# A change to a kernel

A Trainium2 kernel in raw Bass. Each change is traced through the code before it is run; then its result is given, and at the end why.

## The inputs

From the reference program:

~~~python
kernel_name = 'mk_conv_preact_d2_conv_nchw256_r4_79ef8e'
~~~

The reference program's inputs, by name, type and shape:

~~~text
x: float32 [8, 64, 16, 16]
L0_conv_Wq: float32 [64, 64]
L0_conv_Wk: float32 [64, 64]
L0_conv_Wv: float32 [64, 64]
L0_conv_off_w: float32 [144, 64, 3, 3]
L0_conv_off_b: float32 [144]
L0_conv_attn_w: float32 [72, 64, 3, 3]
L0_conv_attn_b: float32 [72]
L0_conv_Wo: float32 [64, 64]
L1_conv_p1_w: float32 [32, 64, 3, 3]
L1_conv_p1_b: float32 [32]
L1_conv_p2_w: float32 [32, 64, 3, 3]
L1_conv_p2_b: float32 [32]
L1_conv_p_w: float32 [64, 32, 3, 3]
L1_conv_p_gn_g: float32 [64]
L1_conv_p_gn_b: float32 [64]
L1_conv_c1_w: float32 [64, 64, 1, 1]
L1_conv_gn1_g: float32 [64]
L1_conv_gn1_b: float32 [64]
L1_conv_c2_w: float32 [64, 64, 3, 3]
L1_conv_c2_b: float32 [64]
~~~

## The kernel

This version passes the check below. Parts that the changes do not touch are left out, as marked.

~~~python
from contextlib import ExitStack
import numpy as np
import concourse.bass as bass
from concourse import mybir
ALU = mybir.AluOpType
ACT = mybir.ActivationFunctionType
F32 = mybir.dt.float32
F32R = mybir.dt.float32r
I32 = mybir.dt.int32
AX_X = mybir.AxisListType.X
N, C, H, W = 8, 64, 16, 16
HEADS, KS = 8, 3
K2 = KS * KS
HD = C // HEADS
CD = 32
P = 128
HALF = N // 2
DUO = 2
HW = H * W
PW = W + 2
NCH = 3 * K2 * HEADS
KHW = K2 * HEADS * W
EPS = 1e-5
LO_ROW = 32
STEP = 0.5 * (W - 1) * (2.0 / W)
CHUNKS = ((0, 2), (2, 4), (6, 4), (10, 4), (14, 2))
NC = len(CHUNKS)
XM = 4
CKM = K2 * XM * HEADS
CXM = XM * HEADS
CVM = XM * C
CONV_BANKS = ((1,), (0, 1), (0, 1), (0, 1), (0,))
WIN = 2
ND = 2 * WIN + 1
PADX = W - 1
VW = W + 2 * PADX
FULL = 2 * (W - 1) + 1
DYS = (0, -1, 1, -2, 2)
STEPS_X = ((-2, 4), (-2, 4), (-2, 4), (-1, 2), (-1, 2))
BASES = (-2, -2, -2, -1, -1)
STEP0 = (0, 4, 8, 12, 14)
BASE0 = 16
CELLS = 21
GROUPS = ((0, 8, 2), (8, 16, 5))
APPLY = ((0,), (1,), (2,), (3, 4))
TERMS = (4, 4, 4, 4, 5)
VCOLS = W + 3
PIECES = (0, 5, VCOLS)
RANGES = ((0, 5), (5, 10), (10, PW))
DVE_IMAGES = (N, N // 2, N)
LOW_TAPS = (0, 5, K2)
BEFORE = (0, 1, 2, 0, 0)
BETWEEN = (3, 2, 2, 0, 0)
WARM_LOAD, WARM_START, WARM_CHUNK = 11, 26, (0, 0, 0, 16, 10)
WARM_IN = (5, 4, 0)
PARTS = 3
G0, G_IN, G_C1, G_P, NORMS = 0, 1, 3, 5, 7
C_GB = 0
C_GD = C_GB + P
C_RAMP = C_GD + P
C_ID = C_RAMP + 2 * W - 1
NCONST = C_ID + P
def shape_constants():
    c = np.zeros((P, NCONST), np.float32)
    i = np.arange(P)
    c[i, C_ID + i] = 1
    same_group = (i[:, None] % C) // 2 == (i[None, :] % C) // 2
    c[:, C_GB:C_GB + P] = 0.5 * (same_group & (i[:, None] // C == i[None, :] // C))
    c[:, C_GD:C_GD + P] = c[:, C_GB:C_GB + P] * np.where(i[:, None] == i[None, :], 1, -1)
    c[:, C_RAMP:C_RAMP + 2 * W - 1] = np.arange(1 - W, W)
    return c
def build(nc, x, consts, w_off, w_v, off_bias, w_o, w12, b12, wp, wc1, wc2, vecs, out):
    with ExitStack() as ctx:
        def sb(name, shape, dt=F32):
            return ctx.enter_context(nc.sbuf_tensor(name, shape, dt))
        def sem(name):
            return ctx.enter_context(nc.semaphore(name))
        cst = sb("cst", [P, NCONST])
        x_b = sb("x_b", [P, HALF, HW])
        w12_s = sb("w12_s", [P, K2, C])
        wc1_s = sb("wc1_s", [P, C])
        wc2_s = sb("wc2_s", [P, K2, C])
        wp_s = sb("wp_s", [P, K2, 2, C])
        w_v_s = sb("w_v_s", [P, C])
        bias_s = sb("bias_s", [P, NCH])
        bias_r = sb("bias_r", [P, NCH], F32R)
        ones_r = sb("ones_r", [P, P], F32R)
        u = sb("u", [P, 3 * K2, W, HEADS])
        mod = sb("mod", [P, K2, W, HEADS])
        dist = sb("dist", [P, 2 * CKM])
        hat = sb("hat", [P, 2, ND, 2 * CKM])
        prod = sb("prod", [P, CELLS * CKM])
        cell_t = sb("cell_t", [P, 4, P])
        cell = sb("cell", [P, ND, CXM])
        vd = sb("vd", [P, ND, 2, VCOLS, C])
        part = sb("part", [P, PARTS, ND, CVM])
        comb_t = sb("comb_t", [P, W // 2, P])
        w_o_s = sb("w_o_s", [P, C])
        edge = sb("edge", [P, CKM])
        vmin = sb("vmin", [P, NC])
        vfar_sum = sb("vfar_sum", [P, NC])
        vflag = sb("vflag", [P, 2, NC])
        vtotal = sb("vtotal", [1, 1])
        vcount = sb("vcount", [1, 1], I32)
        ones = sb("ones", [P, 1])
        warm = sb("warm", [P, 1])
        pow_out = sb("pow_out", [P, 1])
        v, dv = vd[:, :, 0], vd[:, :, 1]
        lo_rows = slice(0, C)
        vfar = part[:, :, :, :].rearrange("p b d s -> p (b d s)")[:, 0:VW * C].rearrange("p (x c) -> p x c", c=C)
        fmove = sb("fmove", [P, 1])
        fcell = sb("fcell", [P, W * HEADS])
        hat_flat = hat[:, :, :, :].rearrange("p b d s -> p (b d s)")
        fdist = hat_flat[:, 0:2 * KHW].rearrange("p (a k q) -> p a k q", a=2, k=K2)
        fprod = hat_flat[:, 2 * KHW:3 * KHW].rearrange("p (k q) -> p k q", k=K2)
        fpart = hat_flat[:, 3 * KHW:3 * KHW + W * C].rearrange("p (x c) -> p x c", c=C)
        far_sum = prod[:, 0:W * C].rearrange("p (x c) -> p x c", c=C)
        far_t = prod[:, W * C:2 * W * C].rearrange("p (j q) -> p j q", q=P)
        vec_s = sb("vec_s", [P, 5])
        b12_s = sb("b12_s", [P, 1])
        bn = sb("bn", [P, NORMS, HALF, 6])
        mv = sb("mv", [P, NORMS, HALF, 2])
        sq = sb("sq", [P, NORMS, N])
        ab = sb("ab", [P, NORMS, 4, N])
        half_pow = sb("half_pow", [P, N])
        x1 = sb("x1", [P, HALF, HW])
        neg_b = sb("neg_b", [P, 1])
        w_raw = prod[0:C, 0:K2 * NCH].rearrange("p (t q) -> p t q", q=NCH)
        with ExitStack() as conv_scope:
            def conv_sb(name, shape, dt=F32R):
                return conv_scope.enter_context(nc.sbuf_tensor(name, shape, dt))
            g_t = conv_sb("g_t", [C, PW, PW, N], F32)
            g_pair = conv_sb("g_pair", [P, PW, PW, N])
            g_cross = conv_sb("g_cross", [P, PW, PW, N])
            w_pair = conv_sb("w_pair", [P, 2 * KS, NCH])
            w_v_pair = conv_sb("w_v_pair", [P, C])
            w_v_cross = conv_sb("w_v_cross", [P, C])
            w_cross = conv_sb("w_cross", [P, K2, NCH])
        g1 = sb("g1", [P, HALF, PW, PW])
        keep = sb("keep", [C, DUO * HW])
        r12, maxima = (v[lo_rows, i].rearrange("p x c -> p (x c)")[:, 0:HALF * HW].rearrange(
            "p (b r q) -> p b r q", b=2, r=2) for i in range(2))
        pooled = sb("pooled", [P, 2, PW, PW])
        c_aff = x_b
        pre = comb_t[:, :, :].rearrange("p j q -> p (j q)").rearrange("p (n q) -> p n q", q=HW)
        g2 = sb("g2", [P, HALF, PW, PW])
        u_flat = u[:, :, :, :].rearrange("p k x h -> p (k x h)")
        res, x1_b = (u_flat[:, i * HALF * HW:(i + 1) * HALF * HW].rearrange("p (n q) -> p n q", q=HW)
                     for i in range(2))
        psum = ctx.enter_context(nc.psum_tensor("bank", [P, 8, 512], F32))
        bank = [psum[:, i, :] for i in range(8)]
        comb_bank, cell_bank, y0_banks = bank[4], bank[5], bank[6:8]
        ld_x = [sem(f"ld_x{i}") for i in range(2)]
        ld_gb = sem("ld_gb")
        ld_cst = sem("ld_cst")
        pow_warm = sem("pow_warm")
        ld_w0 = [sem(f"ld_w0_{i}") for i in range(4)]
        ld_w12, ld_wp, ld_vec, ld_c = sem("ld_w12"), sem("ld_wp"), sem("ld_vec"), sem("ld_c")
        zeroed = sem("zeroed")
        bias_zero = sem("bias_zero")
        v_zero = sem("v_zero")
        w_high = sem("w_high")
        w_pair_ready = sem("w_pair_ready")
        w_split = sem("w_split")
        bias_high = sem("bias_high")
        bias_low = sem("bias_low")
        g_normed = sem("g_normed")
        g_shifted = sem("g_shifted")
        w_v_ready = sem("w_v_ready")
        g_high = sem("g_high")
        g_low = sem("g_low")
        g_copied = sem("g_copied")
        step = sem("step")
        stats_in = sem("stats_in")
        stats_ps = sem("stats_ps")
        var_ready = sem("var_ready")
        rstd_ready = sem("rstd_ready")
# ... lines 178 to 183 left out
        dv_ready = sem("dv_ready")
        moved = [[sem(f"moved{i}_{k}") for i in range(ND)] for k in range(2)]
        base_steps = sem("base_steps")
        off_ps = sem("off_ps")
# ... lines 188 to 196 left out
        part_ready = sem("part_ready")
        part_used = sem("part_used")
        flag_in = sem("flag_in")
        flag_ps = sem("flag_ps")
        flag_sb = sem("flag_sb")
        comb_ts = sem("comb_ts")
        y0_ps = sem("y0_ps")
# ... lines 204 to 232 left out
        v_dram = nc.dram_tensor("v_rows", [P + 2 * (H - 1) * N, W * C], F32, kind="Internal").ap()
# ... lines 234 to 236 left out
        lo, hi = slice(0, C), slice(C, P)
        def inner(tile, n0, n, part=slice(0, P)):
            return tile[part, n0:n0 + n, 1:H + 1, 1:W + 1]
        def rows_cols(ap):
            return ap.rearrange("p (y x) -> p y x", x=W)
        def group_stats(s):
            b, q = {G0: (7, 0), G_IN: (5, 0), G_IN + 1: (4, 0), G_C1: (2, HW), G_C1 + 1: (6, HW), G_P: (0, HW),
                    G_P + 1: (4, HW)}[s]
            return bank[b][:, q:q + 3 * HALF]
        def cell_blocks(c, g):
            q0, q1, _ = GROUPS[g]
            cols = (q1 - q0) * CHUNKS[c][1] * HEADS
            n = -(-cols // P)
            return n, cols // n, 2 * g, bank[(2, 3)[g]]
        def group_ps(c, g):
            q0, q1, _ = GROUPS[g]
            n = (q1 - q0) * CHUNKS[c][1] * HEADS
            return bank[3][:, 2 * P:2 * P + n] if g else cell_bank[:, 0:n]
        def cells_ps(c, i):
            cx = CHUNKS[c][1] * HEADS
            g = 0 if STEP0[i] < GROUPS[0][1] else 1
            q = STEP0[i] - GROUPS[g][0]
            return group_ps(c, g)[:, q * cx:(q + STEPS_X[i][1]) * cx]
        def base_sums(c, engine, queue):
            cx = CHUNKS[c][1] * HEADS
            taps = prod[:, 0:K2 * CELLS * cx].rearrange("p (k s) -> p k s", k=K2)[:, :, BASE0 * cx:CELLS * cx]
            done = 4 * c
            engine.tensor_tensor(taps[:, 0:4], taps[:, 0:4], taps[:, 4:8], ALU.add).then_inc(base_steps, 1)
            queue.wait_ge(base_steps, done + 1)
            engine.tensor_tensor(taps[:, 0:2], taps[:, 0:2], taps[:, 2:4], ALU.add).then_inc(base_steps, 1)
            queue.wait_ge(base_steps, done + 2)
            engine.tensor_tensor(taps[:, 0], taps[:, 0], taps[:, 1], ALU.add).then_inc(base_steps, 1)
            queue.wait_ge(base_steps, done + 3)
            engine.tensor_tensor(cell[:, :, 0:cx], taps[:, 0].rearrange("p (q s) -> p q s", s=cx),
                                 taps[:, 8].rearrange("p (q s) -> p q s", s=cx), ALU.add).then_inc(base_steps, 1)
        R12_BANK, C1_BANK, P_BANK, OUT_BANK = (0, 4), (2, 6), (0, 4), (2, 6)
        def pair_banks(b):
            return psum[:, b:b + 2, 0:HW]
        @block.sync
        def _(sp):
# ... lines 277 to 290 left out
            def row_parts(i):
                d = DYS[i] * N
                return (slice(0, P - d), slice(d, P)) if d > 0 else (slice(-d, P), slice(0, P + d))
            sp.wait_ge(v_zero, 2)
            sp.wait_ge(dv_zero, 1)
            for k, copied in enumerate((1, 4)):
                sp.wait_ge(v_ready, copied)
                sp.wait_ge(dv_ready, k + 1)
                for i in range(1, ND):
                    dst, src = row_parts(i)
                    at = BASES[i] - BASES[0]
# ... lines 302 to 309 left out
            for half in range(2):
                for k in range(2):
                    rows = slice(half * C + k * CD, half * C + (k + 1) * CD)
                    sp.dma_start(wp_s[rows, :, k, :], wp).then_inc(ld_wp, 16)
            sp.wait_ge(flag_sb, 1)
            count = sp.value_load(vcount[0:1, 0:1], min_val=0, max_val=2 * NC * P)
            with sp.If(count > 0):
                sp.wait_ge(far_row_done, 1)
# ... lines 318 to 334 left out
        def _(pool):
# ... lines 336 to 346 left out
            def rstd(s, cols):
                pool.wait_ge(var_ready, s + 1)
                nc.gpsimd.tensor_tensor(ab[:, s, 2, 0:cols], ab[:, s, 1, 0:cols], half_pow[:, 0:cols],
                                        ALU.pow).then_inc(rstd_ready, 1)
            rstd(G0, HALF)
            def borders_and_mask():
                pool.wait_ge(off_ps, NC)
                nc.gpsimd.memset(keep[:, :], 1.0).then_inc(keep_ready, 1)
                pool.wait_ge(keep_ready, 1)
                nc.gpsimd.memset(keep[:, :].rearrange("p (r i) -> p r i", i=W)[:, :, W - 1:W], 0.0)
                for padded in (g1, pooled, g2):
                    last = nc.gpsimd.memset(padded[:, :, :, :], 0.0)
                last.then_inc(borders, 1)
# ... lines 360 to 367 left out
            for c in range(NC):
                pool.wait_ge(prod_ready, ND * (c + 1))
                if c:
                    pool.wait_ge(part_ready, ND * c)
                base_sums(c, nc.gpsimd, pool)
                if c == NC - 2:
# ... lines 374 to 376 left out
        def image_parts(n, r):
            rows, m = (lo, hi)[n // HALF], n % HALF
            xa, xb = max(RANGES[r][0], 1), min(RANGES[r][1], W + 1)
            return (g_t[:, xa:xb, 1:H + 1, n].rearrange("p x y -> p y x"),
                    rows_cols(x_b[rows, m, :])[:, :, xa - 1:xb - 1],
                    ab[rows, G0, 2, m:m + 1], ab[rows, G0, 3, m:m + 1])
        @block.scalar
        def _(act):
# ... lines 385 to 401 left out
            def normalised(r):
                act.wait_ge(g_zero, 1)
                act.wait_ge(norm_ready, 1)
                for n in range(DVE_IMAGES[r], N):
                    to, image, scale, shift = image_parts(n, r)
                    nc.scalar.activation(to, image, ACT.Identity, bias=shift, scale=scale).then_inc(g_ready, 1)
            def copy_high(r):
                act.wait_ge(g_normed, r + 1)
                from_act = sum(N - n for n in DVE_IMAGES[0:r + 1])
                if from_act:
                    act.wait_ge(g_ready, from_act)
                xa, xb = RANGES[r]
                xl = max(xa, 1)
                nc.scalar.activation(g_pair[hi, xl - 1:xb - 1], g_t[:, xl:xb], ACT.Copy).then_inc(g_shifted, 1)
                nc.scalar.activation(g_cross[hi, xa:xb], g_t[:, xa:xb], ACT.Copy).then_inc(g_copied, 1)
            copy_high(0)
            normalised(1)
            copy_high(1)
            def copy_values(half):
                act.wait_ge(v_zero, 2)
                act.wait_ge(v_ps, half + 1)
                for b in range(2 * half, 2 * half + 2):
                    nc.scalar.activation(v[:, 0, 2 + 4 * b:2 + 4 * (b + 1), :],
                                         bank[4 + b][:, :].rearrange("p (x q) -> p x q", q=P)[:, :, 0:C],
                                         ACT.Copy).then_inc(v_ready, 1)
# ... lines 427 to 440 left out
            def sizes(c):
                w = CHUNKS[c][1]
                return w, K2 * w * HEADS
            def functions(c, part, i):
                w, ck = sizes(c)
                return hat[:, c % 2, i, part * ck:(part + 1) * ck].rearrange("p (k x h) -> p k x h", x=w, h=HEADS)
            def displacement(c, part):
                x0, w = CHUNKS[c]
                return u[:, part * K2:(part + 1) * K2, x0:x0 + w, :]
            def sizes_and_modulation(c):
                x0, w = CHUNKS[c]
                xs = slice(x0, x0 + w)
                act.wait_ge(u_ready, c + 1)
                nc.scalar.activation(mod[:, :, xs, :], u[:, 2 * K2:, xs, :], ACT.Sigmoid).then_inc(mod_ready, 1)
                nc.scalar.activation(dist[:, 0:2 * K2 * w * HEADS].rearrange("p (k x h) -> p k x h", x=w, h=HEADS),
                                     u[:, 0:2 * K2, xs, :], ACT.Abs, scale=STEP).then_inc(dist_done, 1)
                if c >= 2:
                    act.wait_ge(prod_ready, ND * (c - 1))
            def row_distances(c):
                for i in range(1, ND):
                    nc.scalar.activation(functions(c, 1, i), displacement(c, 1), ACT.Abs, bias=-float(DYS[i]),
                                         scale=STEP).then_inc(dist_done, 1)
            def short_of(c):
                for i in range(1, ND):
                    nc.scalar.activation(functions(c, 0, i), displacement(c, 0), ACT.Relu, bias=float(i - 2),
                                         scale=-STEP).then_inc(dist_done, 1)
            def row_hats(c):
                _, ck = sizes(c)
                act.wait_ge(dist_done, (2 * ND - 1) * c + ND)
                nc.scalar.activation(hat[:, c % 2, 0, 0:2 * ck], dist[:, 0:2 * ck], ACT.Relu, bias=1.0, scale=-1.0)
                nc.scalar.activation(hat[:, c % 2, 1:ND, ck:2 * ck], hat[:, c % 2, 1:ND, ck:2 * ck], ACT.Relu,
                                     bias=1.0, scale=-1.0).then_inc(hat_ready, 1)
            def steps_x(c):
                _, ck = sizes(c)
                act.wait_ge(dist_done, (2 * ND - 1) * (c + 1))
                nc.scalar.activation(hat[:, c % 2, 1:ND, 0:ck], hat[:, c % 2, 1:ND, 0:ck], ACT.Relu,
                                     bias=1.0, scale=-1.0).then_inc(hat_ready, 1)
                nc.scalar.activation(dist[:, 0:2 * ck], dist[:, 0:2 * ck], ACT.Relu, bias=-float(WIN),
                                     accum_out=vfar_sum[:, c:c + 1]).then_inc(far_test, 1)
            def copy_sums(c, g):
                n, size, b0, bank_ps = cell_blocks(c, g)
                act.wait_ge(tap_ps, len(GROUPS) * c + g + 1)
                if c:
                    act.wait_ge(cell_ps, len(GROUPS) * (c - 1) + g + 1)
                nc.scalar.activation(cell_t[0:size, b0:b0 + n, :],
                                     bank_ps[0:size, 0:n * P].rearrange("p (b q) -> p b q", q=P),
                                     ACT.Copy).then_inc(cell_ts, 1)
            def evacuate(c):
                x0, w = CHUNKS[c]
                act.wait_ge(part_used, ND * (c + 1))
                nc.scalar.activation(comb_t[:, x0 // 2:(x0 + w) // 2, :],
                                     comb_bank[:, 0:w * C].rearrange("p (j q) -> p j q", q=P),
                                     ACT.Copy).then_inc(comb_ts, 1)
# ... lines 494 to 520 left out
            def branches(g):
                act.wait_ge(r12_ps, g + 1)
                both = pair_banks(R12_BANK[g])
                if g:
                    act.wait_ge(scanned, 1)
                nc.scalar.activation(r12[:, 1], both[hi], ACT.Relu, bias=b12_s[hi, 0:1]).then_inc(r12_ready, 1)
                if g:
                    act.wait_ge(scanned, 2)
                nc.scalar.activation(r12[:, 0].rearrange("p r (x y) -> p r y x", y=H),
                                     both[lo].rearrange("p r (y x) -> p r y x", x=W), ACT.Relu,
                                     bias=b12_s[lo, 0:1]).then_inc(r12_ready, 1)
            def affine_c(g):
                act.wait_ge(norm_ready, g + 2)
                for r in range(2):
                    last = nc.scalar.activation(c_aff[:, DUO * g + r, :], pair_banks(C1_BANK[g])[:, r],
                                                ACT.Identity, bias=ab[:, G_C1 + g, 3, r:r + 1],
                                                scale=ab[:, G_C1 + g, 2, r:r + 1])
                last.then_inc(caff_ready, 1)
            def second_input(g):
                n = DUO * g
                act.wait_ge(pre_ready, n + 1)
                nc.scalar.activation(inner(g2, n, 1)[:, 0], rows_cols(pre[:, n, :]), ACT.Relu,
                                     bias=ab[:, G_P + g, 3, 0:1]).then_inc(g2_ready, 1)
# ... lines 544 to 557 left out
        def _(ve):
            steps = [0]
            def tick(ins):
                steps[0] += 1
                ins.then_inc(step, 1)
                return steps[0]
            def link(ins):
                ve.wait_ge(step, tick(ins))
            def norm_stats(s, views, loads=()):
                cols = len(views)
                for n, view in enumerate(views):
                    if loads and n % 2 == 0:
                        ve.wait_ge(loads[n // 2], 32)
                    last = nc.vector.bn_stats(bn[:, s, n, :], view)
                link(last)
                for n in range(cols):
                    last = nc.vector.bn_aggr(mv[:, s, n, :], bn[:, s, n, :])
                last.then_inc(stats_in, 1)
            def group_variance(s, cols=DUO):
                ve.wait_ge(stats_ps, s + 1)
                stat = group_stats(s)
                means, apart = stat[:, 0:2 * cols].rearrange("p (n t) -> p t n", t=2), stat[:, 2 * cols:3 * cols]
                link(nc.vector.tensor_copy(sq[:, s, 0:cols], apart))
                link(nc.vector.tensor_tensor(sq[:, s, 0:cols], apart, sq[:, s, 0:cols], ALU.mult))
                nc.vector.scalar_tensor_tensor(ab[:, s, 1, 0:cols], means[:, 1], EPS, sq[:, s, 0:cols],
                                               ALU.add, ALU.add).then_inc(var_ready, 1)
                link(nc.vector.tensor_copy(ab[:, s, 0, 0:cols], means[:, 0]))
            def affine(s, cols, gamma=None, beta=None, extra=None):
                ve.wait_ge(rstd_ready, s + 1)
                scale, shift = ab[:, s, 2, 0:cols], ab[:, s, 3, 0:cols]
                if gamma is not None:
                    link(nc.vector.tensor_scalar(scale, scale, gamma, None, ALU.mult))
                ins = nc.vector.scalar_tensor_tensor(shift, ab[:, s, 0, 0:cols], -1.0, scale, ALU.mult, ALU.mult)
                if beta is not None:
                    link(ins)
                    ins = nc.vector.tensor_scalar(shift, shift, beta, extra, ALU.add, ALU.add)
                ins.then_inc(norm_ready, 1)
            def far_displacements():
                def wait(n):
                    ve.wait_ge(far, n)
                def run(base, steps):
                    for j, ins in enumerate(steps):
                        ins().then_inc(far, 1)
                        wait(base + j + 1)
                    ve.sem_inc(far_runs, 1)
                    return base + len(steps)
# ... lines 604 to 606 left out
                def hat_steps(a, src, i):
                    t = fdist[:, a]
                    ramp = cst[:, bass.ds(C_RAMP + i, 1)]
                    return [lambda: nc.vector.tensor_copy(fmove[:, :], ramp),
                            lambda: nc.vector.tensor_scalar(t, src, STEP, fmove[:, 0:1], ALU.mult, ALU.subtract),
                            lambda: nc.vector.scalar_tensor_tensor(t, t, -1.0, t, ALU.mult, ALU.min),
                            lambda: nc.vector.tensor_scalar(t, t, 1.0, 0.0, ALU.add, ALU.max)]
                def row_steps(i):
                    return hat_steps(1, uy, i) + [
                        lambda: nc.vector.tensor_tensor(fdist[:, 1], fdist[:, 1], m, ALU.mult)]
                def cell_steps(i):
                    return hat_steps(0, ux, i) + [
                        lambda: nc.vector.tensor_tensor(fprod, fdist[:, 0], fdist[:, 1], ALU.mult),
                        lambda: nc.vector.tensor_reduce(fcell[:, :], fprod.rearrange("p k q -> p q k"),
                                                        AX_X, ALU.add),
                        lambda: nc.vector.tensor_tensor(
                            fpart.rearrange("p x (h e) -> p (x h) e", e=HD),
                            vfar[:, bass.ds(i, W), :].rearrange("p x (h e) -> p (x h) e", e=HD),
                            fcell[:, :].unsqueeze(2).to_broadcast([P, W * HEADS, HD]), ALU.mult),
                        lambda: nc.vector.tensor_tensor(far_sum, far_sum, fpart, ALU.add)]
                ROW, CELL = 5, 8
                per_row = ROW + FULL * CELL
                ve.wait_ge(part_used, ND * NC)
                first = run(0, [lambda: nc.vector.memset(vfar[:, :, :], 0.0),
                                lambda: nc.vector.memset(far_sum, 0.0)])
# ... lines 632 to 640 left out
                for b in range(2):
                    last = nc.vector.tensor_copy(far_t[:, b * W // 4:(b + 1) * W // 4, :],
                                                 bank[b][:, :].rearrange("p (j q) -> p j q", q=P))
                last.then_inc(far_ts, 1)
                ve.wait_ge(far_y, 1)
                for par in range(2):
                    add_input(par, 0, CHUNKS[-1][0] // 2).then_inc(far_added, 1)
                ve.wait_ge(far_added, 2)
            def add_input(par, j0, j1):
                def columns(t):
                    return t[:, :, :].rearrange("p n (y j a) -> p a j y n", a=2, j=W // 2)[:, par, j0:j1]
                return nc.vector.tensor_tensor(columns(x1), y0_banks[par][:, :].rearrange(
                    "p (j y n) -> p j y n", y=H, n=HALF)[:, j0:j1], columns(x_b), ALU.add)
            def residual(c):
                x0, w = CHUNKS[c]
                ve.wait_ge(y0_ps, c + 1)
                for par in range(2):
                    last = add_input(par, x0 // 2, (x0 + w) // 2)
                return last
            nc.vector.memset(g_t[:, :, :, :], 0.0).then_inc(g_zero, 1)
            norm_stats(G0, [x_b[:, n, :] for n in range(HALF)], ld_x)
            group_variance(G0, HALF)
# ... lines 663 to 668 left out
            nc.vector.tensor_copy(w_v_pair[lo, :], w_v_s[lo, :])
            link(nc.vector.tensor_copy(w_v_cross[:, :], w_v_s[:, :]))
            nc.vector.tensor_tensor(w_v_cross[hi, :], w_v_s[hi, :], w_v_cross[hi, :].bitcast(F32),
                                    ALU.subtract).then_inc(w_v_ready, 1)
# ... lines 673 to 675 left out
            from_act = 0
            for r, (xa, xb) in enumerate(RANGES):
                for n in range(DVE_IMAGES[r]):
                    to, image, scale, shift = image_parts(n, r)
                    last = nc.vector.tensor_scalar(to, image, scale, shift, ALU.mult, ALU.add)
                last.then_inc(g_normed, 1)
                from_act += N - DVE_IMAGES[r]
                ve.wait_ge(g_normed, r + 1)
                if from_act:
                    ve.wait_ge(g_ready, from_act)
                nc.vector.tensor_copy(g_pair[lo, xa:xb], g_t[:, xa:xb]).then_inc(g_high, 1)
                ve.wait_ge(g_high, r + 1)
                nc.vector.tensor_tensor(g_cross[lo, xa:xb], g_t[:, xa:xb], g_pair[lo, xa:xb].bitcast(F32),
                                        ALU.subtract).then_inc(g_low, 1)
                if r == 0:
# ... lines 691 to 695 left out
            def chunk(c):
                x0, w = CHUNKS[c]
                cx = w * HEADS
                ck = K2 * cx
                cv = w * C
                cells = prod[:, 0:K2 * CELLS * cx].rearrange("p (k q s) -> p q k s", k=K2, s=cx)
                bases = slice(BASE0, BASE0 + ND)
                def product(i):
                    at, n = STEPS_X[i]
                    base = cells[:, BASE0 + i:BASE0 + i + 1]
                    return nc.vector.tensor_tensor(
                        cells[:, STEP0[i]:STEP0[i] + n],
                        hat[:, c % 2, at + 3:at + 3 + n, 0:ck].rearrange("p d (k s) -> p d k s", s=cx),
                        base.to_broadcast([P, n, K2, cx]), ALU.mult)
                def weighted(to, kind, i, xa, n, stride, weights):
                    v0 = vd[:, i, kind, xa:xa + w, :]
                    moved_by = bass.AP(v0.tensor, v0.offset, [v0.ap[0], [stride, n], [HD, cx], [1, HD]])
                    return nc.vector.tensor_tensor(to.rearrange("p d (q e) -> p d q e", e=HD), moved_by,
                                                   weights.unsqueeze(3).to_broadcast([P, n, cx, HD]), ALU.mult)
                def next_part():
                    n = applied[0]
                    applied[0] += 1
                    if n >= PARTS:
                        ve.wait_ge(part_used, n - PARTS + 1)
                    return part[:, n % PARTS, :, 0:cv]
                def apply_bases():
                    to = next_part()
                    ve.wait_ge(base_steps, 4 * (c + 1))
                    last = weighted(to, 0, 0, x0, ND, 2 * VCOLS * C, cell[:, :, 0:cx])
                    last.then_inc(part_ready, 1)
                def apply_steps(rows):
                    to = next_part()
                    d = 0
                    for i in rows:
                        if c < 2 and i == 0:
                            ve.wait_ge(v_ready, (1, 4)[c])
                            ve.wait_ge(dv_ready, c + 1)
                        if c < 2 and i:
                            ve.wait_ge(moved[c][i], 16)
                        ve.wait_ge(cell_ps, len(GROUPS) * c + (1 if STEP0[i] < GROUPS[0][1] else 2))
                        at, n = STEPS_X[i]
                        last = weighted(to[:, d:d + n], 1, i, x0 + at + 2 - BASES[i] + BASES[0], n, C,
                                        cells_ps(c, i).rearrange("p (d q) -> p d q", d=n))
                        d += n
                    last.then_inc(part_ready, 1)
                ve.wait_ge(hat_ready, 2 * c + 1)
                ve.wait_ge(mod_ready, c + 1)
                if c:
                    ve.wait_ge(base_steps, 4 * c)
                made_bases = tick(nc.vector.tensor_tensor(
                    cells[:, bases], hat[:, c % 2, :, ck:2 * ck].rearrange("p d (k s) -> p d k s", s=cx),
                    mod[:, :, x0:x0 + w, :].rearrange("p k x h -> p k (x h)").unsqueeze(1).to_broadcast(
                        [P, ND, K2, cx]), ALU.mult))
                nc.vector.tensor_tensor_reduce(out=edge[:, 0:ck], in0=hat[:, c % 2, 0, 0:ck],
                                               in1=hat[:, c % 2, 0, ck:2 * ck], scale=1.0, scalar=2.0,
                                               op0=ALU.add, op1=ALU.min, accum_out=vmin[:, c:c + 1])
                ve.wait_ge(step, made_bases)
                ve.wait_ge(hat_ready, 2 * c + 2)
                for i in range(ND):
                    product(i).then_inc(prod_ready, 1)
                if c == NC - 1:
                    ve.wait_ge(prod_ready, ND * NC)
                    window_test()
                for m, rows in enumerate(APPLY):
                    if c and m == 2:
                        residual(c - 1)
                    apply_steps(rows)
                if c == NC - 1:
                    ve.wait_ge(flag_ps, 1)
                    link(nc.vector.tensor_reduce(vtotal[:, :], bank[1][0:1, 0:2 * NC], AX_X, ALU.add))
                    nc.vector.tensor_copy(vcount[:, :], vtotal[:, :]).then_inc(flag_sb, 1)
                apply_bases()
            def window_test():
                ve.wait_ge(far_test, NC)
                nc.vector.tensor_scalar(vflag[:, 0, :], vmin[:, :], 0.0, None, ALU.is_le)
                nc.vector.tensor_scalar(vflag[:, 1, :], vfar_sum[:, :], 0.0, None, ALU.is_gt).then_inc(flag_in, 1)
            for c in range(NC):
                chunk(c)
            ve.wait_ge(flag_sb, 1)
            count = ve.value_load(vcount[0:1, 0:1], min_val=0, max_val=2 * NC * P)
            with ve.If(count > 0):
                far_displacements()
            residual(NC - 1).then_inc(x1_ready, 1)
            def x1_stats(g):
                norm_stats(G_IN + g, [x1[:, DUO * g + j, :] for j in range(DUO)])
            def first_input(g):
                s = G_IN + g
                ve.wait_ge(rstd_ready, s + 1)
                for j in range(DUO):
                    n = DUO * g + j
                    nc.vector.tensor_scalar(inner(g1, n, 1)[:, 0], rows_cols(x1[:, n, :]), ab[:, s, 0, j:j + 1],
                                            ab[:, s, 2, j:j + 1], ALU.subtract, ALU.mult).then_inc(g1_ready, 1)
            ve.wait_ge(x1_ready, 1)
            x1_stats(0)
            group_variance(G_IN)
            x1_stats(1)
            ve.wait_ge(borders, 1)
            first_input(0)
            group_variance(G_IN + 1)
            first_input(1)
            ve.wait_ge(ld_vec, 32)
            nc.vector.tensor_scalar(neg_b[:, :], vec_s[:, 4:5], -1.0, None, ALU.mult).then_inc(neg_ready, 1)
            def c1_stats(g):
                ve.wait_ge(c_ps, g + 1)
                norm_stats(G_C1 + g, [pair_banks(C1_BANK[g])[:, r] for r in range(2)])
            def reverse(ap):
                n = ap.ap[-1][1]
                return bass.AP(ap.tensor, ap.offset + n - 1, [ap.ap[0], [-1, n]])
            def pools(g):
                for k, b in enumerate((1, 0)):
                    ve.wait_ge(r12_ready, 2 * g + k + 1)
                    nc.vector.tensor_tensor_scan(reverse(maxima[:, b].rearrange("p r q -> p (r q)")),
                                                 reverse(keep[:, :]),
                                                 reverse(r12[:, b].rearrange("p r q -> p (r q)")), 0.0,
                                                 ALU.mult, ALU.max).then_inc(scanned, 1)
                ve.wait_ge(scanned, 2 * (g + 1))
                for r, rows in enumerate((lo, hi)):
                    nc.vector.tensor_tensor(pooled[rows, g, 1:H + 1, 1:W + 1],
                                            maxima[:, 0, r].rearrange("p (x y) -> p y x", y=H),
                                            rows_cols(maxima[:, 1, r]), ALU.add).then_inc(pooled_ready, 1)
            def p_stats(g):
                ve.wait_ge(p_ps, g + 1)
                norm_stats(G_P + g, [pair_banks(P_BANK[g])[:, r] for r in range(2)])
            def c1_affine(g):
                affine(G_C1 + g, DUO, vec_s[:, 2:3], vec_s[:, 3:4], vec_s[:, 1:2])
            def both_branches(g):
# ... lines 822 to 825 left out
                for r in range(2):
                    nc.vector.scalar_tensor_tensor(pre[:, DUO * g + r, :], pair_banks(P_BANK[g])[:, r],
                                                   ab[:, s, 2, r:r + 1], c_aff[:, DUO * g + r, :], ALU.mult,
                                                   ALU.add).then_inc(pre_ready, 1)
                n = DUO * g + 1
                ve.wait_ge(pre_ready, n + 1)
                nc.vector.tensor_scalar(inner(g2, n, 1)[:, 0], rows_cols(pre[:, n, :]), ab[:, s, 3, 1:2], 0.0,
                                        ALU.add, ALU.max).then_inc(g2_half, 1)
            def results(g):
                ve.wait_ge(o_ps, g + 1)
                for k in range(DUO):
                    n = DUO * g + k
                    nc.vector.scalar_tensor_tensor(res[:, n, :], pair_banks(OUT_BANK[g])[:, k], neg_b[:, 0:1],
                                                   x1_b[:, n, :], ALU.max, ALU.add).then_inc(res_ready, 1)
            c1_stats(0)
            pools(0)
# ... lines 842 to 858 left out
        def _(pe):
            ident = cst[:, C_ID:C_ID + P]
            def group_mean(s, cols=DUO):
                pe.wait_ge(stats_in, s + 1)
                stat = group_stats(s)
                nc.tensor.matmul(stat[:, 0:2 * cols], cst[:, C_GB:C_GB + P],
                                 mv[:, s, 0:cols, :].rearrange("p n t -> p (n t)"), start=True, stop=True)
                nc.tensor.matmul(stat[:, 2 * cols:3 * cols], cst[:, C_GD:C_GD + P], mv[:, s, 0:cols, 0], start=True,
                                 stop=True).then_inc(stats_ps, 1)
            def keep_warm(n, ps):
                for _ in range(n):
                    nc.tensor.matmul(ps.rearrange("p (a q) -> p a q", q=P), ones_r[:, :],
                                     ones_r[:, :].unsqueeze(1).to_broadcast([P, 4, P]), start=True, stop=True)
            pe.wait_ge(zeroed, 2)
            keep_warm(WARM_LOAD, bank[0][:, :])
            pe.wait_ge(ld_gb, 16)
            group_mean(G0, HALF)
            keep_warm(WARM_START, bank[0][:, :])
            def values(half):
                pe.wait_ge(w_v_ready, 1)
                for ready in (g_low, g_copied, g_shifted):
                    pe.wait_ge(ready, len(RANGES) - 1 + half)
                for x in range(half * W // 2, (half + 1) * W // 2):
                    for src, w in ((g_pair, w_v_pair), (g_cross, w_v_cross)):
                        last = nc.tensor.matmul(bank[4 + x // 4][:, (x % 4) * P:(x % 4 + 1) * P].rearrange(
                            "p (a c) -> p a c", c=C), src[:, x + 1, 1:H + 1, :].rearrange("p y n -> p (y n)"),
                            w[:, :].unsqueeze(1).to_broadcast([P, 2, C]), start=(src is g_pair),
                            stop=(src is g_cross))
                last.then_inc(v_ps, 1)
            def column_ps(c, j):
                if c == 0:
                    return bank[1 + j][:, j * NCH:(j + 1) * NCH]
                return bank[CONV_BANKS[c][j // 2]][:, (j % 2) * NCH:(j % 2 + 1) * NCH]
            def ranges_for(x):
                return 1 + sum(xb <= min(x + KS, PW - 1) for _, xb in RANGES)
            def pair_taps(c, j):
                x = CHUNKS[c][0] + j
                for ready in (g_high, g_shifted):
                    pe.wait_ge(ready, ranges_for(x))
                if c and j == (2 if c == 1 else 0):
                    pe.wait_ge(u_ready, c)
                for t in range(2 * KS):
                    ky, single = t // 2, t % 2
                    nc.tensor.matmul(column_ps(c, j), g_pair[:, x + 2 * single, ky:ky + H, :].rearrange("p y n -> p (y n)"),
                                     w_pair[:, t, :], start=(t == 0), stop=False)
            def cross_taps(c, j):
                x = CHUNKS[c][0] + j
                for ready in (g_low, g_copied):
                    pe.wait_ge(ready, ranges_for(x))
                for t in range(K2):
                    ky, kx = t // KS, t % KS
                    if c == 0 and t in LOW_TAPS:
                        pe.wait_ge(w_split, LOW_TAPS.index(t) + 1)
                    nc.tensor.matmul(column_ps(c, j), g_cross[:, x + kx, ky:ky + H, :].rearrange("p y n -> p (y n)"),
                                     w_cross[:, t, :], start=False, stop=False)
                if c == 0:
                    pe.wait_ge(bias_low, 1)
                last = nc.tensor.matmul(column_ps(c, j), ones_r[:, :], bias_r[:, :], start=False, stop=True)
                if j == CHUNKS[c][1] - 1:
                    last.then_inc(off_ps, 1)
            def conv_column(c, j):
                pair_taps(c, j)
                cross_taps(c, j)
            def tap_sum(c, g):
                q0, _, rows = GROUPS[g]
                n, size, _, out_ps = cell_blocks(c, g)
                cx = CHUNKS[c][1] * HEADS
                pe.wait_ge(prod_ready, ND * c + rows)
                for b in range(n):
                    for t in range(K2):
                        at = (t * CELLS + q0) * cx + b * size
                        last = nc.tensor.matmul(out_ps[0:size, b * P:(b + 1) * P], prod[:, at:at + size], ident,
                                                start=(b == 0 and t == 0), stop=(b == n - 1 and t == K2 - 1),
                                                is_transpose=True)
                last.then_inc(tap_ps, 1)
            def cells_back(c, g):
                n, size, b0, _ = cell_blocks(c, g)
                pe.wait_ge(cell_ts, len(GROUPS) * c + g + 1)
                out_ps = group_ps(c, g)
                for b in range(n):
                    last = nc.tensor.transpose(out_ps[:, b * size:(b + 1) * size], cell_t[0:size, b0 + b, :],
                                               cst[0:size, C_ID:C_ID + size])
                last.then_inc(cell_ps, 1)
            def row_sum(c, m):
                w, nd = CHUNKS[c][1], TERMS[m]
                n = ND * c + m
                pe.wait_ge(part_ready, n + 1)
                for d in range(nd):
                    for j in range(w // 2):
                        last = nc.tensor.matmul(comb_bank[:, j * P:(j + 1) * P], part[:, n % PARTS, d, j * P:(j + 1) * P], ident,
                                                start=(m == 0 and d == 0 and j == 0),
                                                stop=(m == ND - 1 and d == nd - 1 and j == w // 2 - 1),
                                                is_transpose=True)
                last.then_inc(part_used, 1)
            def project(out_banks, src, j0, j1, done):
                for par in range(2):
                    rows = slice(par * C, (par + 1) * C)
                    for half in range(2):
                        last = nc.tensor.matmul(
                            out_banks[par][half * C:(half + 1) * C, j0 * C:j1 * C], w_o_s[rows, :],
                            src[rows, j0:j1, :].rearrange("p j (y n) -> p j y n", n=N)[
                                :, :, :, half * HALF:(half + 1) * HALF], start=True, stop=True)
                last.then_inc(done, 1)
            def y0(c):
                x0, w = CHUNKS[c]
                pe.wait_ge(comb_ts, c + 1)
                project(y0_banks, comb_t, x0 // 2, (x0 + w) // 2, y0_ps)
            pe.wait_ge(w_pair_ready, 2)
            pe.wait_ge(ld_cst, 16)
            for j in range(CHUNKS[0][1]):
                pair_taps(0, j)
            for j in range(CHUNKS[0][1]):
                cross_taps(0, j)
            for half in range(2):
                for j in range(2 * half, 2 * half + 2):
                    conv_column(1, j)
                values(half)
            pe.wait_ge(v_ready, 4)
            pe.wait_ge(ld_w0[3], 16)
            pending = [(c, j) for c in range(2, NC) for j in range(CHUNKS[c][1])]
            for c in range(NC):
                for k in range(BEFORE[c]):
                    conv_column(*pending.pop(0))
                if WARM_CHUNK[c]:
                    pe.wait_ge(u_ready, NC)
                    keep_warm(WARM_CHUNK[c], bank[0][:, :])
                tap_sum(c, 0)
                if c:
                    y0(c - 1)
                cells_back(c, 0)
                tap_sum(c, 1)
                cells_back(c, 1)
                if c == NC - 1:
                    pe.wait_ge(flag_in, 1)
                    nc.tensor.matmul(bank[1][0:1, 0:2 * NC], ones[:, :],
                                     vflag[:, :, :].rearrange("p a c -> p (a c)"), start=True,
                                     stop=True).then_inc(flag_ps, 1)
                for m in range(ND):
                    if m < BETWEEN[c]:
                        conv_column(*pending.pop(0))
                    if c == NC - 1 and m == ND - 1:
                        pe.wait_ge(flag_sb, 1)
                        count = pe.value_load(vcount[0:1, 0:1], min_val=0, max_val=2 * NC * P)
                    row_sum(c, m)
            y0(NC - 1)
            with pe.If(count > 0):
                pe.wait_ge(far_ts, 1)
                for j in range(W // 2):
                    last = nc.tensor.transpose(bank[j // 4][:, (j % 4) * P:(j % 4 + 1) * P],
                                               far_sum[:, 2 * j:2 * j + 2, :].rearrange("p x c -> p (x c)"), ident)
                last.then_inc(far_tp, 1)
                pe.wait_ge(far_ts, 2)
                project(y0_banks, far_t, 0, W // 2, far_y)
            keep_warm(WARM_IN[0], bank[0][:, :])
            group_mean(G_IN)
            keep_warm(WARM_IN[1], bank[0][:, :])
            group_mean(G_IN + 1)
            keep_warm(WARM_IN[2], bank[0][:, :])
            def image(ap):
                return ap.rearrange("p (y x) -> p y x", x=W)
            def window(tile, rows, n, t):
                ky, kx = t // KS, t % KS
                return tile[rows, n, ky:ky + H, kx:kx + W]
            def branch_conv(g, between):
                for t in range(K2):
                    if t in between:
                        group_mean(between[t])
                    for r, rows in enumerate((lo, hi)):
                        for b in range(2):
                            for k in range(2):
                                cols = slice(b * C + k * CD, b * C + (k + 1) * CD)
                                last = nc.tensor.matmul(image(bank[R12_BANK[g] + r][cols, 0:HW]),
                                                        w12_s[rows, t, b * CD:(b + 1) * CD],
                                                        window(g1, rows, DUO * g + k, t),
                                                        start=(t == 0), stop=(t == K2 - 1))
                last.then_inc(r12_ps, 1)
            def skip_conv(g):
                for r, rows in enumerate((lo, hi)):
                    for k in range(2):
                        last = nc.tensor.matmul(image(bank[C1_BANK[g] + r][k * C:(k + 1) * C, 0:HW]), wc1_s[rows, :],
                                                window(g1, rows, DUO * g + k, K2 // 2), start=True, stop=True)
                last.then_inc(c_ps, 1)
            def pool_conv(g, between):
                pe.wait_ge(pooled_ready, 2 * (g + 1))
                for t in range(K2):
                    if t in between:
                        group_mean(between[t])
                    for r, rows in enumerate((lo, hi)):
                        for k in range(2):
                            last = nc.tensor.matmul(image(bank[P_BANK[g] + r][k * C:(k + 1) * C, 0:HW]),
                                                    wp_s[rows, t, k, :], window(pooled, rows, g, t),
                                                    start=(t == 0), stop=(t == K2 - 1))
                last.then_inc(p_ps, 1)
            def out_conv(g, between):
                pe.wait_ge(g2_ready, g + 1)
                pe.wait_ge(g2_half, g + 1)
                for t in range(K2):
                    if t in between:
                        group_mean(between[t])
                    for k, rows in enumerate((lo, hi)):
                        for r in range(2):
                            last = nc.tensor.matmul(image(bank[OUT_BANK[g] + k][r * C:(r + 1) * C, 0:HW]),
                                                    wc2_s[rows, t, :], window(g2, rows, DUO * g + r, t),
                                                    start=(t == 0), stop=(t == K2 - 1))
                last.then_inc(o_ps, 1)
# ... lines 1064 to 1066 left out
            for g in range(2):
                pe.wait_ge(g1_ready, DUO * (g + 1))
                branch_conv(g, {4: G_C1} if g else {})
                skip_conv(g)
            pool_conv(0, {})
# ... lines 1072 to 1074 left out
_LAYOUT = ("x", "consts", "w_off", "w_v", "off_bias", "w_o", "w12", "b12", "wp", "wc1", "wc2", "vecs")
def kernel(**inputs):
# ... lines 1077 to 1083 left out
    def by_tap(off, attn):
        off = off.reshape((HEADS, K2, 2) + off.shape[1:])
        attn = attn.reshape((1, HEADS, K2) + attn.shape[1:])
        both = _np.concatenate([_np.moveaxis(off, 2, 0), attn])
        return _np.swapaxes(both, 1, 2).reshape((NCH,) + attn.shape[3:])
# ... lines 1089 to 1103 left out
    for name in _LAYOUT:
        t = _np.ascontiguousarray(arrays[name])
        feed[f"in_{name}"] = t
        args.append(nc.dram_tensor(f"in_{name}", t.shape, _mybir.dt.from_np(t.dtype), kind="ExternalInput").ap())
    args.append(nc.dram_tensor("out_0", (N, C, H, W), F32, kind="ExternalOutput").ap())
# ... lines 1109 to 1111 left out
~~~

## The check

Each version is built for the chip and then run in the instruction-level simulator with its race detector on. The run must end, and the outputs must be finite and agree with the reference within bounds. A version can fail by a data race, a semaphore race, a deadlock, NaN or inf, wrong values, a read of memory that it has not written, or a refusal by the build. The simulator fills memory that was never written with NaN and refuses most reads of bytes that still belong to an earlier tile. The race detector takes semaphore waits and drains, with what follows from them, as order. Queue order serves between TensorE's matmuls and transposes, except in the row-tile case below; on another engine it does not order a compute instruction's write after an earlier compute instruction's read, whatever the distance. It also counts as data races, when nothing orders them, two engines on one PSUM bank and 32-partition quadrant, reads included; two matmuls from different row tiles of one tiling mode into one bank and quadrant; and two Pool instructions in which different Q7 cores both read or both write the same 16 partitions, the cores being counted from each operand's start partition. A wait on an engine's compute instruction covers its earlier compute instructions. Most reads of SBUF or PSUM bytes last written under another tensor's name are refused, padding included.

## Change 1, to the kernel above

~~~diff
--- before.py
+++ after.py
@@ -42,8 +42,7 @@
 BASE0 = 16
 CELLS = 21
 GROUPS = ((0, 8, 2), (8, 16, 5))
-APPLY = ((0,), (1,), (2,), (3, 4))
-TERMS = (4, 4, 4, 4, 5)
+APPLY = (((0,), (1,), (2,), (3, 4), ()),) * 2 + (((0,), (1,), (), (3, 4), (2,)),) * 3
 VCOLS = W + 3
 PIECES = (0, 5, VCOLS)
 RANGES = ((0, 5), (5, 10), (10, PW))
@@ -53,7 +52,7 @@
 BETWEEN = (3, 2, 2, 0, 0)
 WARM_LOAD, WARM_START, WARM_CHUNK = 11, 26, (0, 0, 0, 16, 10)
 WARM_IN = (5, 4, 0)
-PARTS = 3
+PARTS = 5
 G0, G_IN, G_C1, G_P, NORMS = 0, 1, 3, 5, 7
 C_GB = 0
 C_GD = C_GB + P
@@ -125,11 +124,12 @@
         half_pow = sb("half_pow", [P, N])
         x1 = sb("x1", [P, HALF, HW])
         neg_b = sb("neg_b", [P, 1])
+        g_t = part[0:C, :, :, :].rearrange("p b d s -> p (b d s)")[:, 0:PW * PW * N].rearrange(
+            "p (x y n) -> p x y n", x=PW, y=PW)
         w_raw = prod[0:C, 0:K2 * NCH].rearrange("p (t q) -> p t q", q=NCH)
         with ExitStack() as conv_scope:
             def conv_sb(name, shape, dt=F32R):
                 return conv_scope.enter_context(nc.sbuf_tensor(name, shape, dt))
-            g_t = conv_sb("g_t", [C, PW, PW, N], F32)
             g_pair = conv_sb("g_pair", [P, PW, PW, N])
             g_cross = conv_sb("g_cross", [P, PW, PW, N])
             w_pair = conv_sb("w_pair", [P, 2 * KS, NCH])
@@ -756,15 +756,17 @@
                 if c == NC - 1:
                     ve.wait_ge(prod_ready, ND * NC)
                     window_test()
-                for m, rows in enumerate(APPLY):
+                for m, rows in enumerate(APPLY[c]):
                     if c and m == 2:
                         residual(c - 1)
-                    apply_steps(rows)
-                if c == NC - 1:
-                    ve.wait_ge(flag_ps, 1)
-                    link(nc.vector.tensor_reduce(vtotal[:, :], bank[1][0:1, 0:2 * NC], AX_X, ALU.add))
-                    nc.vector.tensor_copy(vcount[:, :], vtotal[:, :]).then_inc(flag_sb, 1)
-                apply_bases()
+                    if c == NC - 1 and m == ND - 1:
+                        ve.wait_ge(flag_ps, 1)
+                        link(nc.vector.tensor_reduce(vtotal[:, :], bank[1][0:1, 0:2 * NC], AX_X, ALU.add))
+                        nc.vector.tensor_copy(vcount[:, :], vtotal[:, :]).then_inc(flag_sb, 1)
+                    if rows:
+                        apply_steps(rows)
+                    else:
+                        apply_bases()
             def window_test():
                 ve.wait_ge(far_test, NC)
                 nc.vector.tensor_scalar(vflag[:, 0, :], vmin[:, :], 0.0, None, ALU.is_le)
@@ -940,7 +942,7 @@
                                                cst[0:size, C_ID:C_ID + size])
                 last.then_inc(cell_ps, 1)
             def row_sum(c, m):
-                w, nd = CHUNKS[c][1], TERMS[m]
+                w, nd = CHUNKS[c][1], sum(STEPS_X[i][1] for i in APPLY[c][m]) or ND
                 n = ND * c + m
                 pe.wait_ge(part_ready, n + 1)
                 for d in range(nd):
~~~

### Trace

1. Hunks in order.
- `APPLY` becomes one tuple per chunk, `TERMS` goes. Chunks 0 and 1 keep rows 0, 1, 2, (3,4), then `()`. Chunks 2 to 4 use 0, 1, `()`, (3,4), 2.
- `PARTS` 3 to 5: `part` becomes [128, 5, 5, 256].
- `g_t` leaves `conv_scope` and becomes a view of `part[0:C]`. The offsets of `g_pair`, `g_cross` and the weights move, and so does what `g1`, `keep`, `pooled`, `g2` lie over.
- The `chunk` loop calls `apply_bases` where `rows` is empty. The flag reduction moves inside the loop, before m = 4.
- `row_sum` computes `nd` from `APPLY[c][m]`.

2. Shape and bounds of the view. `PW*PW*N` = 18·18·8 = 2592 floats; a `part` row holds 5·5·256 = 6400. Slots are 1280 floats, so `g_t` covers slots 0 and 1 and 32 floats of slot 2, partitions 0 to 63. The merge of contiguous dims is the form `vfar` uses. Vector and Scalar read and write it in SBUF at start partition 0, so operand ranks and start partitions are those of the old tensor. Its first writer is `nc.vector.memset(g_t[:, :, :, :], 0.0)`, under the name `part`, and all printed readers use that name.

3. Space. `part` grows by 2·1280·4 = 10240 B; `conv_scope` loses 2592·4 = 10368 B. The conv-phase peak falls by 128 B. The later group needs 5184 + 2048 + 2592 + 5184 = 15008 B against 34208 B of conv tensors, so it does not set the peak.

4. Does chunk 0 write `part` while `g_t` is still read? The first write is `weighted` at m = 0, after `ve.wait_ge(cell_ps, 1)`. `next_part` gives no wait for n = 0 to 4. The readers are Scalar's `copy_high(r)` (increments `g_shifted`, `g_copied`) and Vector's own copy and subtract (`g_high`, `g_low`). Chunk 0's convolution alone waits only for range 0, since `ranges_for(0)` = `ranges_for(1)` = 1, so that is not enough. The tensor queue, however, runs `values(1)` before `tap_sum(0, 0)`, and `values(1)` waits for `g_low`, `g_copied` and `g_shifted` at 3 − 1 + 1 = 3, all three ranges. `cell_ps` 1 comes from `cells_back(0, 0)`, after those waits. All of Scalar's reads and Vector's subtract are therefore ordered before the write; Vector's copy is ordered by `ve.wait_ge(g_high, r + 1)`. Scalar's writes of images precede its reads through `g_ready`, which `copy_high` waits for.

5. New overlay. With offsets from the conv base: `g1` 0–5184, `keep` to 7232, `pooled` to 9824, `g2` to 15008. Now `g_pair` is 0–10368 and `g_cross` starts at 10368. Column 17 of `g_pair` (9792–10368) is newly covered by `pooled` and `g2`. Pool's memsets follow `pool.wait_ge(off_ps, NC)`, the last column's matmul, whose wait covers every earlier tensor read, `values` included. The last columns waited for `g_high`, `g_shifted`, `g_low`, `g_copied` at `ranges_for(15)` = 1 + 2 = 3. The filler of `g_pair[hi, 17]` is not printed. Column 15 reads it by `x + 2 * single` = 17, so whatever orders that fill before this read orders it before the memset. All four new tensors are filled whole, so no byte stays under the old name in what is read.

6. Slots. `row_sum` uses n % 5 = m. For n = 5 (chunk 1, m = 0), Vector waits for `part_used` 1, the reader of slot 0. For n = 12, `part_used` 8, reader n = 7, slot 2. For n = 24, `part_used` 20, reader n = 19, slot 4. Exact in each case.

7. Terms. Sums of `STEPS_X`: rows 0, 1, 2 give 4 each; (3,4) gives 2 + 2 = 4; `()` gives 0, so `or ND` gives 5. Each matches the planes written. In chunk 2 the counts are 4, 4, 5, 4, 4. `start` sits only at m = 0, d = 0, j = 0, and `stop` at m = 4's own last d. The sum is the same set of 21 planes in another order, a rounding difference only.

8. Does the early `apply_bases` read unready values? It reads `vd[:, 0..4, 0]`. From chunk 2 on, chunk 1 has already waited for `v_ready` 4, `dv_ready` 2 and `moved[1][i]` 16 for i = 1 to 4, with chunk 0 having waited for `moved[0][i]`. Chunks 0 and 1 keep the bases last, after their row waits. It also waits for `base_steps` 4(c+1), so `cell` is complete.

9. Can Pool overwrite `cell` too soon, or close a cycle? `base_sums(c)` waits for `part_ready` ND·c, the whole previous chunk, so the earlier reader is covered. For c = 2: Pool needs `prod_ready` 15 and `part_ready` 10, both met before Vector reaches m = 2, where it waits for `base_steps` 12. For c = 4: `prod_ready` 25, `part_ready` 20, then 20 steps. Pool's block at `c == NC - 2` is left out; if it is `borders_and_mask`, its wait for `off_ps` 5 is met in chunk 2, since 3 + 7 = 10 pending columns end there.

10. Did the looser `part_used` waits guard something else? `prod` is rewritten in chunk c+1 while tensor reads of chunk c could be open. Vector has waited for `cell_ps` 2c+2 in chunk c at (3,4), and `cells_back(c, 1)` follows `tap_sum(c, 1)`. `hat` is guarded by `prod_ready`, and Pool's taps by `base_steps` 4c.

11. PSUM. Row 2 is now read last, from bank 3, columns 256 up. Tensor work at that time goes to bank 4 and, in earlier slots, banks 0 and 1. The next write of bank 3 is `tap_sum(c+1, 1)`, after `row_sum(c, 4)` waited for `part_ready` 5(c+1), which is incremented by that very read. The same wait covers banks 5, 6 and 7, `residual(c - 1)` included.

12. Flag. In chunk 4 at m = 4, Vector waits for `flag_ps`. The tensor queue issues that matmul before all row sums, on `flag_in` from `window_test`, which precedes the applies. It then waits for `flag_sb` before `row_sum(4, 4)`, and Vector increments `flag_sb` before that part. No cycle. `vfar` needs 46·64 = 2944 floats of 6400; the rest of that branch is partly left out.

13. Weighing. No fault was found. The riskiest new access is chunk 0's first write of `part` over `g_t`, closed by `pe.wait_ge(ready, len(RANGES) - 1 + half)` in `values(1)` together with Vector's `cell_ps` wait. The residual risk lies in unprinted lines. The forecast is that the version passes.

Verdict before the run: it passes the check (chance of passing: 89 in 100).

### Result

The version passed the check. It also gave the right result on a Trainium2 chip.

## Why change 1 passed

A near version failed with a data race:

~~~text
RaceCondition: Single-core race (core 0)
READ(vd) without proper synchronization with prior op WRITE(vd) that updates moved2_0 to 16, but this READ only waited on moved2_0 >= 0. The prior op is SDMA packets on HWDGE queue of SP (qSPDynamicHW) engines 0,1,2,3,4,5,6,7,8,9,10,11,12,13,14 (#13 on engine 0).
Prior Instruction I-70 :  SP DMACopy out=[dt.float32@vd_set+4864:[[12160, 120], [1216, 2], [1, 320]]] in=[dt.float32@vd_set+97280:[[12160, 120], [1216, 2], [1, 320]]] queue=qSPDynamicHW mode=Copy oob_is_err=True cce_op=AluOpType.bypass single_packet=False ant_dge_precooked=False  update:S[moved2_0]+=16
[cut]
~~~

From that version to this one:

~~~diff
--- before.py
+++ after.py
@@ -43,6 +43,5 @@
 CELLS = 21
 GROUPS = ((0, 8, 2), (8, 16, 5))
-APPLY = ((0,), (1,), (), (3, 4), (2,))
-TERMS = (4, 4, 5, 4, 4)
+APPLY = (((0,), (1,), (2,), (3, 4), ()),) * 2 + (((0,), (1,), (), (3, 4), (2,)),) * 3
 VCOLS = W + 3
 PIECES = (0, 5, VCOLS)
@@ -758,5 +757,5 @@
                     ve.wait_ge(prod_ready, ND * NC)
                     window_test()
-                for m, rows in enumerate(APPLY):
+                for m, rows in enumerate(APPLY[c]):
                     if c and m == 2:
                         residual(c - 1)
@@ -944,5 +943,5 @@
                 last.then_inc(cell_ps, 1)
             def row_sum(c, m):
-                w, nd = CHUNKS[c][1], TERMS[m]
+                w, nd = CHUNKS[c][1], sum(STEPS_X[i][1] for i in APPLY[c][m]) or ND
                 n = ND * c + m
                 pe.wait_ge(part_ready, n + 1)
~~~

The order of the additions could most easily have broken at `apply_bases`. It reads `vd[:, i, 0]` for all five rows in one instruction, yet its own waits are only `ve.wait_ge(base_steps, 4 * (c + 1))` and, from the sixth part on, the `part_used` wait in `next_part`. The moved rows come from SP's DMAs and are waited for only in `apply_steps`, by `if c < 2 and i: ve.wait_ge(moved[c][i], 16)`.

The near version used `((0,), (1,), (), (3, 4), (2,))` in every chunk. In chunk 0 the bases then came third, when only `moved[0][1]` had been waited for. The message fits: `moved2_0` is row 2, piece 0; offset 4864 is 2·2432, row 2 of `vd`; 120 partitions is 128 − 8; 320 is five columns of 64. The message's line for the reader is cut, but in the printed code only chunk 0's `apply_bases` reads row 2 of `vd` before the wait for `moved[0][2]`, and the lines that differ move exactly that read behind it.

Here the new `APPLY` keeps `()` last in chunks 0 and 1, and `enumerate(APPLY[c])` selects it. Chunk 0 has then waited for `moved[0][1..4]` and chunk 1 for `moved[1][1..4]`. From chunk 2 on both pieces have landed, so the bases may come third. The rule comes from the code and the message; the Trainium skill's DMA page likewise says that data has landed only at the full semaphore increment.

The trace in hindsight. The forecast was right. Step 8 decided it: it names the five rows read, the waits of chunks 0 and 1, and why the bases may move forward only from chunk 2. That is what the near version lacked. Step 13 ranked the overlay of `g_t` on `part` as riskiest; step 4 closes it, step 5 treats the separate overlay of the later tensors on the convolution tensors, and the pass agrees with both. Recounted: 10240 B against 10368 B, 15008 B of 34208 B, waits of 3 in `values(1)`, `part_used` 1, 8 and 20, terms 4, 4, 5, 4, 4. Steps 5, 9 and 12 rested partly on left-out lines: the filler of `g_pair[hi, 17]`, Pool's block at `NC - 2`, and the far branch. The pass settles the first two as far as the check ran them; whether it entered the far branch is not shown.

To carry over. When a change reorders instructions on one engine, and one of them reads everything while the DMA waits sit in its neighbours, list per loop trip which semaphores have been waited for before it, the first trips above all.
